# A change to a kernel

A Trainium2 kernel in raw Bass for eight cores. Each change is traced through the code before it is run; then its result is given, and at the end why.

## The kernel

This version passes the check below. Parts that the changes do not touch are left out, as marked.

~~~python
from contextlib import ExitStack
import numpy as np
import concourse.bass as bass
from concourse import mybir
F32 = mybir.dt.float32
F32R = mybir.dt.float32r
BF16 = mybir.dt.bfloat16
I32 = mybir.dt.int32
ALU = mybir.AluOpType
ACT = mybir.ActivationFunctionType
AX = mybir.AxisListType
CORES = 8
P = 128
BATCH, SEQ, D = 4, 512, 512
SHARERS = CORES // BATCH
KC = D // P
QT = SEQ // P
OWN = P // SHARERS
OWN_SEQ = SEQ // SHARERS
OT = OWN_SEQ // P
HEADS, HD = 32, 16
# ... lines 22 to 29 left out
UH = 4
UNITS = HEADS // UH
CH = P // HD
CHUNKS = HEADS // CH
STACKS = 5
PARTS = 3
# ... lines 36 to 38 left out
USED = MAX0 + PARTS
V0 = 64
KV_COLS = V0 + HD
GATED = E0 * R0 + E0
PICKED = Z1 + A1
# ... lines 44 to 55 left out
    at = {g: iter(steps) for g in "AB"}
# ... lines 57 to 63 left out
class Attention:
    def __init__(self, tag, own_k, width, groups, half, pieces, done_with, first, alone, buffers, views=None):
        self.first, self.alone, self.buffers = first, alone, buffers
        self.tag, self.own_k, self.width, self.half = tag, own_k, width, half
        self.queries = width * QT
        self.rows = self.queries // P
# ... lines 70 to 80 left out
        self.at = {item: i for i, item in enumerate(order)}
        self.max_at = {item: i for i, item in enumerate(x for x in order if x[0] == "A")}
    def keys(self, g):
        qt = self.groups[g][0]
        return (qt + 1) * P * (QT // self.rows)
ATT0 = Attention(
    "m_", False, P,
    [(0, (0, 1, 2, 3)), (1, (0, 1)), (1, (2, 3))] + [(qt, (j,)) for qt in (2, 3) for j in range(UH)], 5,
    [(0, (0, 1)), (0, (2, 3)), (1, (1, 2)), (1, (3,)), (2, (2, 3)), (3, (3,))], (2, 4, 5, 6), 4, 3, 3)
ATT1 = Attention(
    "h_", True, OWN,
    [(0, (0, 1)), (0, (2, 3))] + [(1, (j,)) for j in range(UH)], 4,
    [(kt, (0, 1, 2, 3)) for kt in range(QT)],
    (1, 2, 3, 4), 6, 4, 2, (2, 2, 4, 4))
def macaron(nc, w, out):
# ... lines 96 to 108 left out
    with ctx:
        x = sb("x", [P, QT, D])
        act_high, act_low = split("act", [P, KC, SEQ])
        ident, identb = sb("ident", [P, P]), sb("identb", [P, P], BF16)
# ... lines 113 to 120 left out
        w_b1 = sb("w_b1", [Z1 + 1, D])
        gate_b = sb("gate_b", [P, A1])
        b_qk1 = sb("b_qk1", [P, 2 * CHUNKS])
        b_o1 = sb("b_o1", [P, D])
        b_v1 = sb("b_v1", [P, CHUNKS])
        sums = sb("sums", [P, 2, SEQ // HD])
        neg_max = sb("neg_max", [P, QT, UH])
        nm_parts = sb("nm_parts", [P, PARTS * UH * QT], BF16)
        nm_rest = sb("nm_rest", [P, QT, UH])
        nm_rows = sb("nm_rows", [PARTS * UH * QT, P], BF16)
        key_parts = sb("key_parts", [1, 3, SEQ], BF16)
        slope, slope_rest = sb("slope", [HEADS, 2, HD]), sb("slope_rest", [HEADS, 1])
        slope_parts = sb("slope_parts", [HEADS, PARTS], BF16)
        rest = sb("rest", [P, SEQ])
        number8 = sb("number8", [P, E0])
        mx, pick = sb("mx", [P, QT]), sb("pick", [P, QT])
        hit, gate = sb("hit", [P, QT, E0]), sb("gate", [P, QT, E0])
# ... lines 138 to 140 left out
        def shared(first, then):
            made = []
            sizes = [sum((2 if t == BF16 else 4) * int(np.prod(s[1:])) for _, s, t in each) for each in (first, then)]
            with ExitStack() as c:
                made.append([sb(n, s, t, c) for n, s, t in first])
            with ExitStack() as c:
                made.append([sb(n, s, t, c) for n, s, t in then])
            sb(first[0][0] + "_place", [P, max(sizes) // 4])
            return made
        def pair(name, shape):
            return [(name + "_high", shape, F32R), (name + "_low", shape, F32R)]
        full = [P, KC, D]
        (w_ar0, w_b0), (x_own,) = shared([("w_ar0", [P, KC, GATED], F32), ("w_b0", [P, D], F32)],
# ... lines 154 to 160 stand in the diff
        (key_rows, v_first, vv0, k_parts0, slope_rows), (vv1,) = shared(
            [("key_rows", [4, SEQ], F32), ("v_first", [KV_COLS, SEQ], F32), ("vv0", [P, QT, HD, 2], F32),
             ("k_parts0", [HD, TERMS, SEQ], BF16), ("slope_rows", [HEADS, TERMS, SEQ], BF16)],
            [("vv1", [P, QT, HEADS, HD, 2], F32)])
        (q0, kv0, o0), kv1 = shared([("w_q0", full, F32), ("w_kv0", [P, KC, KV_COLS], F32), ("w_o0", full, F32)],
                                    pair("w_v1", full) + pair("w_k1", full))
        w_v1, w_k1 = kv1[0:2], kv1[2:4]
        half_w = [P, KC, D // 2]
        first, then = shared(
            pair("w_q0", full) + pair("w_kv0", [P, KC, KV_COLS])
            + [("Qs0", [USED, STACKS, UH, SEQ], BF16)] + pair("w_o0", full)
            + [("staged", half_w, F32)] + pair("cut", half_w),
            pair("w_base", full) + [("gap", [P, D + P], F32)]
            + [("Qs1", [USED, STACKS, UH, OWN_SEQ], BF16), ("Ks1", [USED, STACKS, UH, SEQ], BF16)] + pair("w_q1", full))
# ... lines 175 to 183 left out
        (lora_a, lora_b), (o_raw,) = shared([("lora_a", [P, D], F32), ("lora_b", [P, D], F32)], [("o_raw", [P, 2, SEQ], F32)])
        (rout,), (wzT,) = shared([("rout", [E1, D], F32)], [("wzT", [Z1 + 1, QT, P], F32)])
# ... lines 186 to 188 left out
        Y = [ps(f"Y{t}", [P, 512]) for t in range(QT)]
        pS = [ps(f"S{i}", [P, 2, 512]) for i in range(2)]
        Z = [pS[t // 2][:, t % 2, :] for t in range(QT)]
        turning, pO = Y[0:3], Y[3]
        slope_dram = dram("slope_terms", (TERMS, HEADS, SEQ), BF16)
        inv_dram = {"m_": dram("inv0", (CHUNKS, CH, SEQ)), "h_": dram("inv1", (CHUNKS, CH, OWN_SEQ))}
        cut_dram = {n: dram(n + "_cut", (2, P, KC, D)) for n in ("w_q1", "w_o1")}
# ... lines 196 to 207 left out
        ln_names = "s_ln xhat xt_ready xt_high "
        F = {"a_": sems("ab_", ln_names + "up_done s_gate wh_done wt_ready wt_done y_ready x_done"),
             "c_": sems("cd_", ln_names + "xt_low z_ready s_gate s_mix lg_done ex_done wz_done wt_ready wt_done y_ready x_done"),
             "p_": sems("pq_", ln_names + "xt_low v_ready v_done")}
        F.update({"b_": F["a_"], "d_": F["c_"], "q_": F["p_"]})
        def nth(tag, t):
            return t + 1 + (QT if tag in ("b_", "d_", "q_") else 0)
# ... lines 215 to 221 stand in the diff
            AT[at.tag] = s
        HEAD0 = [("Q", 0), ("K", 0)] + [("Q", c) for c in range(1, CHUNKS)]
        HEAD1 = [(kind, c) for c in range(CHUNKS) for kind in "KQ"]
        BANKS0 = [Z[0], Z[3], Z[1], Z[2], Y[3]]
        BANKS1 = [Z[0], Z[2], Z[1], Z[3], Y[3], Z[2], Z[3], Y[3]]
        BANK_BEFORE1 = {5: 1, 6: 3, 7: 4}
        START = steps_of("a_", FFN0) + steps_of("p_", ("ln", "T"))
# ... lines 229 to 233 left out
        def tile_of(t):
            return slice(t * P, (t + 1) * P)
        def x_of(tag):
            return x_own if tag == "d_" else x
        def head_items(at):
            return HEAD1 if at.own_k else HEAD0
        def head_bank(at, i):
            return (BANKS1 if at.own_k else BANKS0)[i]
        Q_TERMS, K_TERMS = ((0, 3, 5), (1, 4), (2,)), ((0, 1, 2), (3, 4), (5,))
        def term_slots(at, kind, c):
            if not at.own_k and kind == "K":
                return k_parts0
            parts = q_parts0 if not at.own_k else q_parts1 if kind == "Q" else k_parts1
            return parts[:, TERMS * (c % at.buffers):TERMS * (c % at.buffers + 1)]
        def term(at, kind, c, i):
            return term_slots(at, kind, c)[:, i, 0:at.queries if kind == "Q" else SEQ]
# ... lines 250 to 252 left out
        def scores_view(at, i):
            kt, members = at.pieces[i]
            buf, wide = pS[i % 2], at.queries - kt * at.width
            if not at.own_k:
# ... lines 257 to 261 left out
        def probs_of(at, kt, members):
            if not at.own_k:
                return probs[kt % 2][:, (members[0] - kt) * UH * P:(members[-1] + 1 - kt) * UH * P].rearrange("p (b w) -> p b w", w=UH * P)
            wide = at.queries - kt * at.width
            view = probs[kt % 2][:, 0:UH * wide].rearrange("p (j w) -> p j w", w=wide)
            each = at.views[kt]
            return view if each == len(members) else view.rearrange("p (i j) w -> p i j w", j=each)
        def probs_for(at, kt, j):
            wide = at.queries - kt * at.width
            if at.own_k:
                return probs[kt % 2][:, j * wide:(j + 1) * wide]
            return probs[kt % 2][:, 0:UH * wide].rearrange("p (b j w) -> p b j w", j=UH, w=P)[:, :, j, :]
# ... lines 274 to 279 left out
        def stack_loaded(eng, at, n):
            eng.wait_ge(AT[at.tag]["slopes_in"], 16)
            eng.wait_ge(AT[at.tag]["loaded"][n % STACKS], (UH + n // STACKS * (UH + 1)) * 16)
            if at.own_k:
                eng.wait_ge(AT[at.tag]["keys_loaded"][n % STACKS], (n // STACKS + 1) * UH * 16)
# ... lines 285 to 290 left out
        def load_heads(eng, at, n, kind, stack, out_sem):
            for j in range(UH):
                slots = term_slots(at, kind, n // 2)
                eng.dma_start(stack[0:SLOPE0, n % STACKS, j, :], slots[(n % 2) * UH + j::CH]).then_inc(out_sem, 16)
        def queries(at, n):
            return (Qs1 if at.own_k else Qs0)[:, n % STACKS]
        def keys(at, n, j, rows, cols):
            return Ks1[0:rows, n % STACKS, j, cols] if at.own_k else k_all[0:rows, cols]
        with nc.Block() as block:
            @block.tensor
            def _(pe):
                def products(dst, factors, start=True, stop=True):
                    for i, (a, b) in enumerate(factors):
                        last = pe.matmul(dst, a, b, start=start and i == 0, stop=stop and i == len(factors) - 1)
                    return last
# ... lines 306 to 311 left out
                def act_cols(cols):
                    return lambda k: (act_high[:, k, cols], act_low[:, k, cols])
                def keep_busy(count):
                    for _ in range(count):
                        pe.matmul(Z[3].rearrange("p (k q) -> p k q", q=P), identb[:],
                                  identb[:].unsqueeze(1).broadcast_to([P, 512 // P, P]), start=True, stop=True)
                def turn_rows(tag, t):
                    s = F[tag]
                    keep_busy(BUSY.get((tag, "T", t), 0))
                    pe.wait_ge(s["xhat"], nth(tag, t))
                    for k in range(KC):
                        last = pe.transpose(Y[t][:, k * P:(k + 1) * P], xhat[:, t, k * P:(k + 1) * P], ident[:])
                    last.then_inc(s["xt_ready"], 1)
                def up(tag, t):
# ... lines 326 to 329 left out
                    products(Y[t][:, 0:GATED], [(xT[:, k, tile_of(t)], w_ar0[:, k, :]) for k in range(KC)]
                             ).then_inc(s["up_done"], 1)
                def turn_gated(tag, t):
                    s = F[tag]
                    pe.wait_ge(s["wh_done"], nth(tag, t))
                    pe.transpose(Y[t][:, 0:P], wh[:, t, :], ident[:]).then_inc(s["wt_ready"], 1)
# ... lines 336 to 352 left out
                def turn_mixed(tag, t):
                    s = F[tag]
                    pe.wait_ge(s["wz_done"], nth(tag, t))
                    pe.transpose(Z[t][0:Z1, 0:P], wz[:, t, :], ident[:]).then_inc(s["wt_ready"], 1)
# ... lines 357 to 360 left out
                def values_of_tile(tag, t):
# ... lines 362 to 366 left out
                    products(Y[t][:], thrice(act_cols(tile_of(t)), lambda k: (w_v1[0][:, k, :], w_v1[1][:, k, :]))
                             ).then_inc(s["v_ready"], 1)
                def output(at, t, chunks):
                    s, weights = AT[at.tag], w_o1 if at.own_k else w_o0
                    pe.wait_ge(s["norm_done"], chunks[-1] + 1 + (t if chunks[-1] == CHUNKS - 1 else 0))
                    if chunks[0] == 0:
                        if t == QT - 1:
                            pe.wait_ge(s["o_done"], UNITS)
                        if t == 0:
                            for item in at.items[-TURNS:]:
                                item_read(pe, at, item)
                            if at.own_k:
                                pe.wait_ge(cut_in["w_o1"], 2 * KC * 16)
                            else:
                                pe.wait_ge(high0, 3)
                                pe.wait_ge(low0, 2 + CHUNKS)
                    last = products(Y[t][:], thrice(act_cols(tile_of(t)), lambda k: (weights[0][:, k, :], weights[1][:, k, :]), chunks),
                                    start=chunks[0] == 0, stop=chunks[-1] == CHUNKS - 1)
                    if chunks[-1] == CHUNKS - 1:
                        last.then_inc(s["out_done"], 1)
                run = {"T": turn_rows, "up": up, "down": down, "z": low_rank, "base": base, "experts": experts, "V": values_of_tile}
                def step(tag, name, tiles):
                    for t in tiles:
                        if name == "turn":
                            (turn_gated if tag in ("a_", "b_") else turn_mixed)(tag, t)
                        elif name == "out":
                            output(ATT0 if tag == "m_" else ATT1, t, range(CHUNKS - 1, CHUNKS))
                        elif name in run:
                            run[name](tag, t)
                def project(at, i, kind, c, tokens=slice(0, SEQ)):
                    s = AT[at.tag]
                    cols = slice(c * P, (c + 1) * P)
                    if not at.own_k:
                        weights = w_kv0 if kind == "K" else w_q0
                        cols = slice(0, KV_COLS) if kind == "K" else cols
                    else:
                        weights = w_k1 if kind == "K" else w_q1
                    if at.own_k and kind == "Q":
                        moving = lambda k: tuple(a[:, k, :].rearrange("p (t q) -> p t q", q=P)[:, :, 0:OWN] for a in (act_high, act_low))
                        tokens = slice(0, at.queries)
                    else:
                        moving = lambda k: (act_high[:, k, tokens], act_low[:, k, tokens])
                    if at.own_k and i in BANK_BEFORE1:
                        pe.wait_ge(s["rest_done"], BANK_BEFORE1[i] + 1)
                    last = products(head_bank(at, i)[0:cols.stop - cols.start, tokens],
                                    thrice(lambda k: (weights[0][:, k, cols], weights[1][:, k, cols]), moving))
                    if tokens.stop == (at.queries if kind == "Q" else SEQ):
                        last.then_inc(s["proj"], 1)
                def max_scores(at, n, lo, hi):
                    s = AT[at.tag]
                    for g in range(lo, hi):
# ... lines 418 to 423 left out
                        wide, mask = at.keys(g), causal_own if at.own_k else causal
                        masked = SHARERS * P if at.own_k else P
                        view = turning[at.at[item] % 3][:, 0:len(heads) * wide].rearrange("p (h k) -> p h k", k=wide)
                        for i, j in enumerate(heads):
                            pe.matmul(view[:, i, :], queries(at, n)[0:MAX0, j, tile_of(qt)],
                                      keys(at, n, j, MAX0, slice(0, wide)), start=i == 0, stop=False)
                        pe.matmul(view[:, :, wide - masked:wide], identb[:],
                                  mask[:].unsqueeze(1).broadcast_to([P, len(heads), masked]),
                                  start=False, stop=True).then_inc(s["ready"], 1)
                def max_rows(at, n):
# ... lines 434 to 436 left out
                    rows = PARTS * UH * at.rows
                    pe.matmul(turning[at.at[item] % TURNS][0:rows, 0:P], nm_parts[:, 0:rows], identb[:], start=True, stop=True
                              ).then_inc(s["ready"], 1)
                def scores(at, n, i):
# ... lines 441 to 446 left out
                    if at.own_k:
                        each, wide = at.views[kt], at.queries - kt * at.width
                        for a in range(0, len(members), each):
                            bank = pS[i % 2][:, a // each, 0:each * wide].rearrange("p (j w) -> p j w", w=wide)
                            for b in range(each):
                                j = members[a + b]
                                pe.matmul(bank[:, b, :], keys(at, n, j, USED, tile_of(kt)), queries(at, n)[:, j, kt * at.width:at.queries],
                                          start=b == 0, stop=False)
                            last = pe.matmul(bank[:, :, 0:at.width], identb[:],
                                             causal_t[:, 0:at.width].unsqueeze(1).broadcast_to([P, each, at.width]),
                                             start=False, stop=True)
                    else:
                        for b, qt in enumerate(members):
                            bank = pS[i % 2][:, b, :].rearrange("p (j w) -> p j w", w=P)
                            last = pe.matmul(bank, keys(at, n, 0, USED, tile_of(kt)), queries(at, n)[:, :, tile_of(qt)],
                                             start=True, stop=qt != kt)
                            if qt == kt:
                                last = pe.matmul(bank, identb[:], causal_t[:].unsqueeze(1).broadcast_to([P, UH, P]), start=False, stop=True)
                    last.then_inc(s["s_ready"], 1)
                def values(at, n, kt):
# ... lines 467 to 470 left out
                    if kt == 0 and n == 0:
                        pe.wait_ge(s["rest_done"], len(head_items(at)))
                    for j in range(UH):
                        v = (vv1[:, kt, n * UH + j] if at.own_k else vv0[:, kt]).rearrange("p d s -> p (d s)")
                        last = pe.matmul(pO[32 * j:32 * (j + 1), kt * at.width:at.queries], v, probs_for(at, kt, j),
                                         start=kt == 0, stop=kt == QT - 1)
                    last.then_inc(s["pv_done"], 1)
# ... lines 478 to 487 stand in the diff
                    max_scores(at, 1, 0, at.half)
                    for n in range(UNITS):
                        ahead, after = n + 1 < UNITS, n + 2 < UNITS
                        two = NP - QT
                        scores(at, n, 0)
                        if n == 0:
                            pe.wait_ge(s["rest_done"], len(head_items(at)) - 1)
                            if not at.own_k:
                                pe.wait_ge(s["v_read"], 1)
# ... lines 497 to 524 left out
                            max_scores(at, n + 2, 2, at.half)
                        if not ahead:
                            for t in range(2, at.rows - 1):
                                output(at, t, range(EARLY))
                        values(at, n, 3)
                    pe.wait_ge(s["exp_done"], UNITS * NP)
                    gather(at, UNITS - 2)
                    for t in range(at.rows):
# ... lines 533 to 538 stand in the diff
                        pe.matmul(Y[0][:, k * PICKED:k * PICKED + Z1], lora_a[:, k * P:(k + 1) * P],
                                  sel_er[:].rearrange("p a r -> p (a r)"), start=k == 0, stop=True, skip_group_check=True)
                        last = pe.matmul(Y[0][:, k * PICKED + Z1:(k + 1) * PICKED], rout[:, k * P:(k + 1) * P], sel_e16[:],
                                         start=False, stop=True, skip_group_check=True)
                    last.then_inc(picked, 1)
                    pe.matmul(Y[1][0:Z1, :], sel_er[:].rearrange("p a r -> p (a r)"), lora_b[:], start=True, stop=True).then_inc(picked, 1)
                    pe.matmul(Y[2][:, 0:A1], bias_bc[:], sel_e16[:], start=True, stop=True).then_inc(picked, 1)
                def project_group(tiles):
# ... lines 547 to 564 left out
                pe.wait_ge(low0, 1 + CHUNKS)
# ... lines 566 to 568 left out
                pe.wait_ge(s["v_in"], 1)
                for t in range(QT):
                    last = pe.transpose(Z[3][:, t * HD:(t + 1) * HD],
                                        v_first[V0:KV_COLS, tile_of(t)], ident[V0:KV_COLS, V0:KV_COLS])
                last.then_inc(s["v_ready"], 1)
                pe.wait_ge(s["kv_in"], 16)
# ... lines 575 to 594 left out
                for i, (kind, c) in enumerate(HEAD1):
# ... lines 596 to 603 left out
                    project(ATT1, i, kind, c, slice(first_half.stop, SEQ) if i in EARLY_KEYS else slice(0, SEQ))
# ... lines 605 to 608 left out
            def _(act):
                def take_rows(tag, t):
                    s = F[tag]
                    act.wait_ge(s["xt_ready"], nth(tag, t))
                    act.copy((xT if tag in ("a_", "b_") else act_high)[:, :, tile_of(t)],
                             Y[t][:].rearrange("p (k q) -> p k q", k=KC)).then_inc(s["xt_high"], 1)
                def take_turned(tag, t):
                    s = F[tag]
                    act.wait_ge(s["wt_ready"], nth(tag, t))
                    if tag in ("a_", "b_"):
                        act.copy(whT[:, t, :], Y[t][:, 0:P]).then_inc(s["wt_done"], 1)
                    else:
                        act.copy(wzT[0:Z1, t, :], Z[t][0:Z1, 0:P]).then_inc(s["wt_done"], 1)
                def take_values(tag, t):
                    s = F[tag]
                    act.wait_ge(s["v_ready"], t + 1)
                    act.copy(vv1[:, t, :, :, 0], Y[t][:].rearrange("p (h d) -> p h d", h=HEADS)).then_inc(s["v_done"], 1)
# ... lines 626 to 635 left out
                def high(at, i):
                    s, (kind, c) = AT[at.tag], head_items(at)[i]
                    rows, wide = slice(0, HD if kind == "K" and not at.own_k else P), at.queries if kind == "Q" else SEQ
                    act.wait_ge(s["proj"], i + 1)
                    if c >= at.buffers:
                        for n in (2 * (c - at.buffers), 2 * (c - at.buffers) + 1):
                            if kind == "Q":
                                act.wait_ge(s["loaded"][n], UH * 16)
                            else:
                                act.wait_ge(s["keys_loaded"][n], UH * 16)
                    dst, src = term(at, kind, c, (Q_TERMS if kind == "Q" else K_TERMS)[0][0]), head_bank(at, i)[rows, 0:wide]
                    if at.own_k:
                        col = c + (CHUNKS if kind == "K" else 0)
                        act.activation(dst, src, ACT.Identity, bias=b_qk1[:, col:col + 1]).then_inc(s["hi_done"], 1)
                    else:
                        act.copy(dst, src).then_inc(s["hi_done"], 1)
                def high_again(at, i):
# ... lines 653 to 655 left out
                    act.copy(again(at, kind, c), h.unsqueeze(1).broadcast_to([h.shape[0], 2, h.shape[1]]))
                def middle(at, i):
# ... lines 658 to 660 left out
                    act.copy(m, rest[0:m.shape[0], 0:m.shape[1]]).then_inc(s["mid_done"], 1)
                def middle_again(at, i):
# ... lines 663 to 665 left out
                    act.copy(term(at, kind, c, two), term(at, kind, c, one)).then_inc(s["again_done"], 1)
                def take_picked():
                    act.wait_ge(picked, 1)
                    act.copy(w_z1[0][:].rearrange("p k m -> p (k m)"), Y[0][:, 0:KC * PICKED]).then_inc(pick_read, 1)
                    act.wait_ge(picked, 2)
                    act.copy(w_b1[0:Z1, :], Y[1][0:Z1, :]).then_inc(pick_read, 1)
                    act.wait_ge(picked, 3)
                    act.copy(gate_b[:], Y[2][:, 0:A1]).then_inc(pick_read, 1)
                def copy_max(at, n):
# ... lines 675 to 678 left out
                    rows = PARTS * UH * at.rows
                    act.copy(nm_rows[0:rows, :], turning[at.at[("M", n)] % TURNS][0:rows, 0:P]).then_inc(s["rows_out"], 1)
# ... lines 681 to 687 left out
                def units(at):
                    s, NP = AT[at.tag], len(at.pieces)
                    for n in range(UNITS):
                        for i in range(NP - 2):
                            exps(at, n, i)
                        if n + 1 < UNITS:
                            copy_max(at, n + 1)
                        exps(at, n, NP - 2)
                        exps(at, n, NP - 1)
                        if n >= 2:
# ... lines 698 to 703 stand in the diff
                        for i, (m, (h, _)) in enumerate(((kv0, w_kv0), (q0, w_q0))):
                            act.wait_ge(got_raw0[i], 16)
                            act.copy(h[:], m[:]).then_inc(high0, 1)
                    if tag == "select":
                        act.wait_ge(s_pick, 1)
                        act.activation(lprior[:], prior[:], ACT.Ln).then_inc(prior_log, 1)
                s = AT["m_"]
# ... lines 711 to 717 left out
                act.copy(v_first[V0:KV_COLS, :], head_bank(ATT0, 1)[V0:KV_COLS, :]).then_inc(s["v_in"], 1)
# ... lines 719 to 748 left out
            def _(dve):
                V_SCALE = (1024.0 / 27.0) ** 2
                LN = 9
                def norm(tag, tiles):
                    s, G = F[tag], len(tiles)
                    base = (nth(tag, tiles[0]) - 1) * LN
                    def each(i, op):
                        for j, t in enumerate(tiles):
# ... lines 757 to 759 left out
                    def statistics(t, v, y, a):
                        if tag == "a_":
                            dve.wait_ge(got_x[t], 16)
                        elif tag in ("b_", "d_"):
                            dve.wait_ge(AT["m_" if tag == "b_" else "h_"]["x_done"], t + 1)
                        else:
                            before = {"p_": "a_", "c_": "b_", "q_": "c_"}[tag]
                            dve.wait_ge(F[before]["x_done"], nth(before, t))
# ... lines 768 to 770 left out
                    each(2, lambda t, v, y, a: dve.tensor_scalar(v, mean_var[:, t, 1:2], EPS, V_SCALE, ALU.add, ALU.mult))
                    each(3, lambda t, v, y, a: dve.tensor_scalar(y.bitcast(I32), v.bitcast(I32), -0.5, RSQRT_MAGIC + SIGN_BIT,
                                                                 ALU.mult, ALU.add))
                    each(4, lambda t, v, y, a: dve.scalar_tensor_tensor(a, y, v, y, ALU.mult, ALU.mult))
                    each(5, lambda t, v, y, a: dve.scalar_tensor_tensor(a, a, -10.0 / 3.0, a, ALU.add, ALU.mult))
                    each(6, lambda t, v, y, a: dve.scalar_tensor_tensor(y, a, 5.0, y, ALU.add, ALU.mult))
                    each(7, lambda t, v, y, a: dve.scalar_tensor_tensor(a, y, v, y, ALU.mult, ALU.mult))
                    each(8, lambda t, v, y, a: dve.scalar_tensor_tensor(y, a, -64.0 / 3.0, y, ALU.add, ALU.mult))
                    for j, t in enumerate(tiles):
                        dve.wait_ge(s["s_ln"], base + (LN - 1) * G + j + 1)
                        dve.tensor_scalar(xhat[:, t, :], x_of(tag)[:, t, :], mean_var[:, t, 0:1], ln_y[:, t:t + 1],
                                          ALU.subtract, ALU.mult).then_inc(s["xhat"], 1)
                def low_rows(tag, tiles):
# ... lines 784 to 786 left out
                    for t in tiles:
                        dve.wait_ge(s["xt_high"], nth(tag, t))
                        dve.tensor_tensor(act_low[:, :, tile_of(t)], Y[t][:].rearrange("p (k q) -> p k q", k=KC),
                                          act_high[:, :, tile_of(t)].bitcast(F32), ALU.subtract).then_inc(s["xt_low"], 1)
                def route(tag, tiles):
                    s, G = F[tag], len(tiles)
                    base = 4 * (nth(tag, tiles[0]) - 1)
                    def each(i, op):
                        for j, t in enumerate(tiles):
# ... lines 796 to 801 left out
                    each(1, lambda t, lo, m, p: dve.scalar_tensor_tensor(hit[:, t, :], lo, m, number8[:], ALU.is_ge, ALU.mult))
                    each(2, lambda t, lo, m, p: dve.tensor_reduce(p, hit[:, t, :], AX.X, ALU.min))
                    each(3, lambda t, lo, m, p: dve.tensor_scalar(gate[:, t, :], number8[:], p, m, ALU.is_equal, ALU.mult))
                    each(4, lambda t, lo, m, p: dve.tensor_tensor(wh[:, t, :].rearrange("p (e r) -> p e r", e=E0),
                                                                  Y[t][:, 0:E0 * R0].rearrange("p (e r) -> p e r", e=E0),
                                                                  gate[:, t, :].unsqueeze(2).broadcast_to([P, E0, R0]), ALU.mult))
                def add_half(tag, tiles):
                    s = F[tag]
                    for t in tiles:
                        xt = x_of(tag)[:, t, :]
                        dve.wait_ge(s["y_ready"], nth(tag, t))
                        dve.scalar_tensor_tensor(xt, Y[t][:], 0.5, xt, ALU.mult, ALU.add).then_inc(s["x_done"], 1)
                def logits(tag, tiles):
                    s = F[tag]
                    for t in tiles:
                        dve.wait_ge(s["z_ready"], nth(tag, t))
                        dve.tensor_tensor(lg[:, t, :], Z[t][:, Z1:PICKED], gate_b[:], ALU.add).then_inc(s["s_gate"], 1)
# ... lines 819 to 821 left out
                def mix(tag, tiles):
                    s, G = F[tag], len(tiles)
                    base = 2 * (nth(tag, tiles[0]) - 1)
                    for t in tiles:
                        dve.wait_ge(s["ex_done"], nth(tag, t))
                        dve.reciprocal(rs[:, t:t + 1], sm[:, t:t + 1]).then_inc(s["s_mix"], 1)
                    for j, t in enumerate(tiles):
                        dve.wait_ge(s["s_mix"], base + j + 1)
                        dve.tensor_scalar(al[:, t, :], ex[:, t, :], rs[:, t:t + 1], 2.0, ALU.mult, ALU.mult).then_inc(s["s_mix"], 1)
                    for j, t in enumerate(tiles):
                        dve.wait_ge(s["s_mix"], base + G + j + 1)
                        dve.tensor_tensor(wz[:, t, :].rearrange("p (a r) -> p a r", a=A1),
                                          Z[t][:, 0:Z1].rearrange("p (a r) -> p a r", a=A1),
                                          al[:, t, :].unsqueeze(2).broadcast_to([P, A1, R1]), ALU.mult).then_inc(s["wz_done"], 1)
                def add_output(tag, tiles):
                    s = AT[tag]
                    for t in tiles:
                        xt = (x_own if tag == "h_" else x)[:, t, :]
                        dve.wait_ge(s["out_done"], t + 1)
                        if tag == "h_":
                            dve.wait_ge(s["s_bias"], t + 1)
                        dve.tensor_tensor(xt, Y[t][:], xt, ALU.add).then_inc(s["x_done"], 1)
# ... lines 844 to 846 left out
                def low(at, i):
# ... lines 848 to 850 left out
                    rows, wide = slice(0, h.shape[0]), h.shape[1]
                    src, left = head_bank(at, i)[rows, 0:wide], rest[rows, 0:wide]
# ... lines 853 to 855 left out
                    if at.own_k:
                        col = c + (CHUNKS if kind == "K" else 0)
                        dve.scalar_tensor_tensor(left, src, b_qk1[:, col:col + 1], h, ALU.add, ALU.subtract).then_inc(s["rest_done"], 1)
                    else:
                        dve.tensor_tensor(left, src, h, ALU.subtract).then_inc(s["rest_done"], 1)
                    if i < at.alone:
                        dve.tensor_copy(again(at, kind, c), h.unsqueeze(1).broadcast_to([rows.stop, 2, wide]))
# ... lines 863 to 877 left out
                def split_max(at, n):
                    s = AT[at.tag]
                    parts = nm_parts[:, 0:PARTS * UH * at.rows].rearrange("p (i h t) -> p i t h", i=PARTS, h=UH)
                    found, left = neg_max[:, 0:at.rows, :], nm_rest[:, 0:at.rows, :]
# ... lines 882 to 891 left out
                def normalise_rest(at):
                    for t in range(at.rows // 2, at.rows):
                        normalise_last(at, t)
                def invert_sums(at, c):
                    s = AT[at.tag]
                    for i in range(2):
                        dve.wait_ge(s["packed"][i], (c + 1) * 32)
                    view = sums[:, c % 2, 0:at.queries // HD]
                    dve.reciprocal(view, view).then_inc(s["inverted"], 1)
# ... lines 901 to 907 stand in the diff
                        dve.wait_ge(s["s_norm"], k + 2)
                        dve.scalar_tensor_tensor(l, o, b_v1[:, c:c + 1], h.bitcast(F32), ALU.add, ALU.subtract).then_inc(s["norm_done"], 1)
                    else:
                        dve.tensor_copy(h, o).then_inc(s["s_norm"], 1)
                        dve.wait_ge(s["s_norm"], k + 2)
                        dve.tensor_tensor(l, o, h.bitcast(F32), ALU.subtract).then_inc(s["norm_done"], 1)
# ... lines 914 to 926 stand in the diff
                    split_max(at, 0)
                    if not at.own_k:
                        dve.wait_ge(s["v_ready"], 1)
                        dve.tensor_copy(vv0[:, :, :, 0], Z[3][:, 0:QT * HD].rearrange("p (t d) -> p t d", t=QT)).then_inc(s["v_read"], 1)
                    for i in range(4, len(head_items(at))):
                        low(at, i)
                    maxima(at, 1, 0, at.half)
                    for n in range(UNITS):
# ... lines 935 to 938 left out
                            invert_sums(at, n // 2 - 1)
                        if at.own_k and 2 <= n < 2 + OT:
                            if n == 2:
                                dve.wait_ge(own_in, QT * 16)
                            xt = x_own[:, n - 2, :]
                            dve.tensor_tensor(xt, xt, b_o1[:], ALU.add).then_inc(s["s_bias"], 1)
                        if n + 2 < UNITS:
# ... lines 946 to 951 stand in the diff
                    ins.then_inc(s_pick, 1)
                    dve.wait_ge(s_pick, k)
                def picks_first():
                    dve.wait_ge(got_raw1, 7 * 16)
                    dve.wait_ge(iotas, 3)
                    one(1, dve.tensor_scalar(prior[:], prior[:], 1e-12, None, ALU.add))
                    one(2, dve.tensor_copy(act_f[:], act_i[:]))
                    one(3, dve.tensor_scalar(act_n[:], act_f[:], 0.0, float(E1), ALU.is_lt, ALU.mult))
# ... lines 960 to 963 left out
                def picks_rest():
# ... lines 965 to 969 left out
                    one(12, dve.tensor_tensor(sel_er[:], sel_e[:].unsqueeze(2).broadcast_to([P, A1, R1]),
                                              sel_r[:].unsqueeze(1).broadcast_to([P, A1, R1]), ALU.mult))
# ... lines 972 to 974 left out
                    one(15, dve.tensor_scalar(bias_bc[:], ones16[:], rb[:, 0:1], None, ALU.mult))
                    one(16, dve.memset(wzT[Z1:Z1 + 1, :, :], 1.0))
                def query_weights_low(c):
                    cols = slice(c * P, (c + 1) * P)
                    dve.wait_ge(high0, 2)
                    dve.tensor_tensor(w_q0[1][:, :, cols], q0[:, :, cols], w_q0[0][:, :, cols].bitcast(F32), ALU.subtract).then_inc(low0, 1)
# ... lines 981 to 1001 left out
                dve.tensor_scalar(causal[:], pos_row[:, 0:P], pos_col[:, 0:1], MASKED, ALU.is_gt, ALU.mult).then_inc(masks, 1)
                dve.tensor_scalar(causal_t[:], pos_row[:, 0:P], pos_col[:, 0:1], MASKED, ALU.is_lt, ALU.mult).then_inc(masks, 1)
                dve.tensor_scalar(causal_own[:], pos_row[:], pos_col[:, 1:2], MASKED, ALU.is_gt, ALU.mult).then_inc(masks, 1)
# ... lines 1005 to 1021 left out
            def _(pool):
                places = {"w_v1": w_v1, "w_k1": w_k1, "w_base": w_base}
                def half_cols(i):
                    return slice(HALVES[i][1] * (D // 2), (HALVES[i][1] + 1) * (D // 2))
                def load_half(i):
                    pool.dma_start(staged[:], w[HALVES[i][0]].rearrange("(c p) m -> p c m", p=P)[:, :, half_cols(i)]).then_inc(got_staged, 16)
                def split_half(i):
                    name, cols = HALVES[i][0], half_cols(i)
                    cuts = sum(n not in places for n, _ in HALVES[:i])
                    if name in places:
                        h, l = (p[:, :, cols] for p in places[name])
# ... lines 1033 to 1039 left out
                    for k in range(KC):
                        last = pool.tensor_copy(h[:, k], staged[:, k])
                    last.then_inc(split1, 1)
                    pool.wait_ge(split1, 2 * i + 1)
                    for k in range(KC):
                        last = pool.tensor_tensor(l[:, k], staged[:, k], h[:, k].bitcast(F32), ALU.subtract)
                    last.then_inc(split1, 1)
# ... lines 1047 to 1049 left out
                    if name not in places:
                        for p in range(2):
                            pool.dma_start(cut_dram[name][p, :, :, cols], cut[p][:].bitcast(F32)).then_inc(cut_stored, 16)
                pool.memset(ident[:], 0.0).then_inc(zeroed, 1)
# ... lines 1054 to 1058 left out
                for m in (ident, identb):
# ... lines 1060 to 1079 left out
                pool.tensor_copy(slope_rows[:].rearrange("h (k i) t -> h k i t", i=PARTS),
                                 slope_parts[:].unsqueeze(1).unsqueeze(3).broadcast_to([HEADS, TERMS // PARTS, PARTS, SEQ])
# ... lines 1082 to 1085 left out
                for k in range(KC):
                    last = pool.tensor_copy(w_o0[0][:, k], o0[:, k])
                last.then_inc(high0, 1)
                pool.wait_ge(high0, 3)
                for k in range(KC):
                    for half in (slice(0, D // 2), slice(D // 2, D)):
                        last = pool.tensor_tensor(w_o0[1][:, k, half], o0[:, k, half], w_o0[0][:, k, half].bitcast(F32), ALU.subtract)
                last.then_inc(low0, 1)
                pool.wait_ge(low0, 2 + CHUNKS)
                for i in range(len(HALVES)):
                    split_half(i)
                pool.wait_ge(AT["m_"]["out_done"], QT)
                for t in range(QT):
                    pool.memset(vv1[:, t, :, :, 1], 1.0).then_inc(ones_in, 1)
                for n in range(UNITS):
                    terms_done(pool, ATT1, HEAD1.index(("K", n // 2)))
                    if n == 0:
                        pool.wait_ge(AT["m_"]["out_done"], QT)
# ... lines 1104 to 1106 left out
            def _(sp):
                def chunks(name):
                    return w[name].rearrange("(c p) m -> p c m", p=P)
                def load_stack(at, n):
                    s, stack = AT[at.tag], Qs1 if at.own_k else Qs0
# ... lines 1112 to 1114 left out
                    if n >= STACKS:
                        sp.dma_start(stack[SLOPE0:MAX0, n % STACKS], slope_dram[:, n * UH:(n + 1) * UH, 0:at.queries]
                                     ).then_inc(s["loaded"][n % STACKS], 16)
                def load_slopes(at):
                    stack = (Qs1 if at.own_k else Qs0)[SLOPE0:MAX0]
                    sp.dma_start(stack.rearrange("k n j t -> k (n j) t"), slope_dram[:, 0:STACKS * UH, 0:at.queries]
                                 ).then_inc(AT[at.tag]["slopes_in"], 16)
                def load_max(at, n):
                    s, rows = AT[at.tag], PARTS * UH * at.rows
                    sp.wait_ge(s["rows_out"], n + 1)
                    sp.dma_start(queries(at, n)[MAX0:USED, :, :], nm_rows[0:rows, :]).then_inc(s["max_in"], 16)
                def pack(at, n):
                    s, c, r = AT[at.tag], n // 2, (n % 2) * UH * HD
                    rows = slice(r, r + UH * HD)
                    if n % 2 == 0 and c >= 2:
                        sp.wait_ge(s["norm_done"], c - 1)
                        sp.wait_ge(s["inv_out"], (c - 1) * 16)
                    sp.wait_ge(s["o_done"], n + 1)
                    sp.dma_start(sums[rows, c % 2, 0:at.queries // HD], o_raw[1:P:2 * HD, n % 2, 0:at.queries]
                                 ).then_inc(s["packed"][n % 2], 16)
                    sp.dma_start(oT[rows, c % 2, 0:at.queries], o_raw[0:P:2, n % 2, 0:at.queries]).then_inc(s["packed"][n % 2], 16)
                def store_inverses(at, c):
                    s = AT[at.tag]
                    sp.wait_ge(s["inverted"], c + 1)
                    sp.dma_start(inv_dram[at.tag][c].rearrange("h (d q) -> (h d) q", d=HD), sums[:, c % 2, 0:at.queries // HD]
                                 ).then_inc(s["inv_out"], 16)
                def load_inverses(at, c):
                    s = AT[at.tag]
# ... lines 1143 to 1149 stand in the diff
                    for n in range(UNITS):
                        if n + 1 < UNITS:
                            load_max(at, n + 1)
                        if n % 2 == 0 and n >= 2:
                            store_inverses(at, n // 2 - 1)
                            load_inverses(at, n // 2 - 1)
                        if at.own_k and 1 <= n <= KC:
# ... lines 1157 to 1161 left out
                        if n // 2 < CHUNKS - 1:
# ... lines 1163 to 1173 left out
                for k in range(2):
                    sp.dma_start(slope[:, k, :], w["slopes"][:, k, :, 0:HD]).then_inc(got_slope, 16)
# ... lines 1176 to 1189 left out
                for k in range(3):
                    sp.dma_start(k_all[SLOPE0 + k * PARTS:SLOPE0 + (k + 1) * PARTS, :],
                                 key_parts[:, k:k + 1, :].broadcast_to([1, PARTS, SEQ])).then_inc(keys_in, 16)
# ... lines 1193 to 1199 left out
                sp.dma_start(k_all[0:SLOPE0, :], k_parts0[:]).then_inc(s["kv_in"], 16)
# ... lines 1201 to 1203 left out
                sp.wait_ge(s["out_done"], QT)
# ... lines 1205 to 1208 left out
                sp.dma_start(Ks1[SLOPE0:USED].rearrange("k n j t -> k (n j) t"),
                             k_all[SLOPE0:USED, :].unsqueeze(1).broadcast_to([USED - SLOPE0, STACKS * UH, SEQ])).then_inc(keys1_in, 16)
                load_slopes(ATT1)
                for t in range(QT):
                    sp.wait_ge(F["c_"]["x_done"], t + 1)
# ... lines 1214 to 1217 left out
                for t in range(OT):
                    sp.wait_ge(F["d_"]["x_done"], nth("d_", t))
                    sp.dma_start(out[t], x_own[:, t, :]).then_inc(stored, 16)
                sp.wait_ge(stored, OT * 16)
HALVES = [("w_q1", 0), ("w_v1", 0), ("w_q1", 1), ("w_v1", 1), ("w_o1", 0), ("w_k1", 0), ("w_o1", 1), ("w_k1", 1),
# ... lines 1223 to 1225 left out
def kernel(**inputs):
# ... lines 1227 to 1229 left out
    def by_dim(m):
        return m.reshape(*m.shape[:-1], CHUNKS, CH, HD).swapaxes(-1, -2).reshape(m.shape)
# ... lines 1232 to 1234 left out
    slopes = (HD ** 0.5 * 2.0 ** (-0.25 * np.arange(1, HEADS + 1))).astype(np.float32)
    hi = (slopes.view(np.uint32) & np.uint32(0xFFFFF000)).view(np.float32)
    same = {
        "ar0": np.concatenate([g["L0_ffn_A"].reshape(E0 * R0, D).T, g["L0_ffn_route_w"].T], axis=1),
        "b0": g["L0_ffn_Bw"].transpose(0, 2, 1).reshape(E0 * R0, D),
        "wq0": by_dim(g["L0_attn_Wq"]),
        "wkv0": np.concatenate([kv[:, :HD]] * 3 + [np.zeros_like(kv[:, :HD]), kv[:, HD:]], axis=1),
        "wo0": g["L0_attn_Wo"],
        "w_q1": by_dim(wqkv[:, :D]),
        "w_k1": by_dim(wqkv[:, D:2 * D]),
        "w_v1": wqkv[:, 2 * D:],
        "w_o1": g["L1_attn_w_out"].T,
        "bqk1": np.concatenate([by_dim(b_qkv[:D]), by_dim(b_qkv[D:2 * D])]).reshape(2 * CHUNKS, P).T,
        "bv1": b_qkv[2 * D:].reshape(CHUNKS, P).T,
# ... lines 1249 to 1251 left out
        "lora_a": g["L1_ffn_lora_A"].reshape(E1 * R1, D),
        "lora_b": g["L1_ffn_lora_B"].transpose(0, 2, 1).reshape(E1 * R1, D),
# ... lines 1254 to 1280 left out
    rows = np.stack([r.results[c]["out_x"] for c in range(CORES)]).reshape(BATCH, SHARERS, QT, OWN, D)
    return np.ascontiguousarray(rows.transpose(0, 2, 1, 3, 4).reshape(BATCH, SEQ, D))
~~~

## The check

Each version is built for the chip and then run in the instruction-level simulator with its race detector on. The run must end, and the outputs must be finite and agree with the reference within bounds. A version can fail by a data race, a semaphore race, a deadlock, NaN or inf, wrong values, a read of memory that it has not written, or a refusal by the build. The simulator fills memory that was never written with NaN and refuses most reads of bytes that still belong to an earlier tile. The race detector takes semaphore waits and drains, with what follows from them, as order. Queue order serves between TensorE's matmuls and transposes, except in the row-tile case below; on another engine it does not order a compute instruction's write after an earlier compute instruction's read, whatever the distance. It also counts as data races, when nothing orders them, two engines on one PSUM bank and 32-partition quadrant, reads included; two matmuls from different row tiles of one tiling mode into one bank and quadrant; and two Pool instructions in which different Q7 cores both read or both write the same 16 partitions, the cores being counted from each operand's start partition. A wait on an engine's compute instruction covers its earlier compute instructions. Most reads of SBUF or PSUM bytes last written under another tensor's name are refused, padding included.

## Change 1, to the kernel above

~~~diff
--- before.py
+++ after.py
@@ -154,7 +154,7 @@
                                          [("x_own", [P, OT, D], F32)])
         (q_parts0,), (q_parts1, k_parts1) = shared([("q_parts0", [P, 3 * TERMS, SEQ], BF16)],
                                                    [("q_parts1", [P, 2 * TERMS, OWN_SEQ], BF16), ("k_parts1", [P, 2 * TERMS, SEQ], BF16)])
-        (xhat,), (oT, den) = shared([("xhat", [P, QT, D], F32)], [("oT", [P, 2, SEQ], F32), ("den", [P, 2, SEQ], F32)])
+        (xhat,), (oT, den, last_inv) = shared([("xhat", [P, QT, D], F32)], [("oT", [P, 2, SEQ], F32), ("den", [P, SEQ], F32), ("last_inv", [P, QT, P], F32)])
         (xT, wh, whT), probs = shared([("xT", [P, KC, SEQ], F32), ("wh", [P, QT, E0 * R0], F32), ("whT", [P, QT, P], F32)],
                                       [("probs0", [P, UH * SEQ], F32), ("probs1", [P, UH * (SEQ - P)], F32)])
         k_all = sb("k_all", [USED, SEQ], BF16)
@@ -215,7 +215,7 @@
         AT = {}
         for at in (ATT0, ATT1):
             s = sems(at.tag, "proj hi_done rest_done mid_done lo_done again_done ready bank_read s_split max_split rows_out max_in slopes_in s_ready exp_done pv_done o_done "
-                             "gathered inverted inv_out inv_in norm_done s_norm out_done x_done " + ("s_bias" if at.own_k else "kv_in v_in v_ready v_read"))
+                             "gathered turned_sums last_inverted last_wide spread inverted inv_out inv_in norm_done s_norm out_done x_done " + ("s_bias" if at.own_k else "kv_in v_in v_ready v_read"))
             s["keys_loaded"] = [sem(f"{at.tag}keys_loaded{i}") for i in range(STACKS if at.own_k else 0)]
             s["loaded"] = [sem(f"{at.tag}loaded{i}") for i in range(STACKS)]
             s["packed"] = [sem(f"{at.tag}packed{i}") for i in range(2)]
@@ -478,10 +478,17 @@
                 def gather(at, n):
                     s, r = AT[at.tag], (n % 2) * UH * HD
                     pe.wait_ge(s["o_done"], n + 1)
-                    for i, bank in enumerate(Z[0:2]):
-                        last = pe.matmul(bank[r:r + UH * HD, 0:at.queries], ident[:, i:P:2], o_raw[:, n % 2, 0:at.queries],
-                                         start=True, stop=True)
-                    last.then_inc(s["gathered"], 1)
+                    for t in range(at.rows):
+                        last = pe.matmul(Z[1][:, t * CH + (n % 2) * UH:t * CH + (n % 2 + 1) * UH], o_raw[:, n % 2, tile_of(t)],
+                                         ident[:, 1:P:2 * HD], start=True, stop=True)
+                    last.then_inc(s["turned_sums"], 1)
+                    pe.matmul(Z[0][r:r + UH * HD, 0:at.queries], ident[:, 0:P:2], o_raw[:, n % 2, 0:at.queries],
+                              start=True, stop=True).then_inc(s["gathered"], 1)
+                def spread_inverses(at):
+                    s = AT[at.tag]
+                    for t in range(at.rows):
+                        pe.wait_ge(s["last_wide"], t + 1)
+                        pe.transpose(Z[2][:, tile_of(t)], last_inv[:, t, :], ident[:]).then_inc(s["spread"], 1)
                 def units(at):
                     G, NP, s = len(at.groups), len(at.pieces), AT[at.tag]
                     mid = (at.half + G + 1) // 2
@@ -533,6 +540,8 @@
                         output(at, t, range(EARLY if t < max(2, at.rows - 1) else 0, CHUNKS - 1))
                         if t == 0:
                             gather(at, UNITS - 1)
+                        if t == 1:
+                            spread_inverses(at)
                 def pick_active():
                     pe.wait_ge(s_pick, PICKS)
                     for k in range(KC):
@@ -698,6 +707,10 @@
                             act.wait_ge(s["packed"][n % 2], (n // 2) * 32)
                         act.wait_ge(s["pv_done"], (n + 1) * QT)
                         act.copy(o_raw[:, n % 2, 0:at.queries], pO[:, 0:at.queries]).then_inc(s["o_done"], 1)
+                    act.wait_ge(s["last_inverted"], 1)
+                    for t in range(at.rows):
+                        act.copy(last_inv[:, t, :].rearrange("p (h d) -> p h d", h=CH),
+                                 hit[:, t, :].unsqueeze(2).broadcast_to([P, CH, HD])).then_inc(s["last_wide"], 1)
                 for (tag, name), tiles in merged(START, GROUPS, START_ORDER):
                     step(tag, name, tiles)
                     if tag == "cut":
@@ -901,7 +914,7 @@
                 def normalise(at, c, src, cols, inverses, k):
                     s, o = AT[at.tag], oT[:, c % 2, cols]
                     h, l = act_high[:, c, cols], act_low[:, c, cols]
-                    dve.tensor_tensor(o, src, den[:, inverses, cols], ALU.mult).then_inc(s["s_norm"], 1)
+                    dve.tensor_tensor(o, src, inverses, ALU.mult).then_inc(s["s_norm"], 1)
                     dve.wait_ge(s["s_norm"], k + 1)
                     if at.own_k:
                         dve.tensor_scalar(h, o, b_v1[:, c:c + 1], None, ALU.add).then_inc(s["s_norm"], 1)
@@ -914,13 +927,17 @@
                 def normalise_chunk(at, c):
                     dve.wait_ge(AT[at.tag]["inv_in"], (c + 1) * 16)
                     cols = slice(0, at.queries)
-                    normalise(at, c, oT[:, c % 2, cols], cols, 0, 2 * c)
+                    normalise(at, c, oT[:, c % 2, cols], cols, den[:, cols], 2 * c)
                 def normalise_last(at, t):
-                    s, c, k, cols = AT[at.tag], CHUNKS - 1, 2 * (CHUNKS - 1) + 3 * t, tile_of(t)
+                    s, c, cols = AT[at.tag], CHUNKS - 1, tile_of(t)
                     dve.wait_ge(s["gathered"], 2)
-                    dve.reciprocal(den[:, 1, cols], Z[1][:, cols]).then_inc(s["s_norm"], 1)
-                    dve.wait_ge(s["s_norm"], k + 1)
-                    normalise(at, c, Z[0][:, cols], cols, 1, k + 1)
+                    dve.wait_ge(s["spread"], t + 1)
+                    normalise(at, c, Z[0][:, cols], cols, Z[2][:, cols], 2 * (c + t))
+                def invert_last(at):
+                    s = AT[at.tag]
+                    dve.wait_ge(s["turned_sums"], 2)
+                    dve.reciprocal(hit[:, 0:at.rows, :], Z[1][:, 0:at.rows * CH].rearrange("p (t h) -> p t h", h=CH)
+                                   ).then_inc(s["last_inverted"], 1)
                 def units(at):
                     G, s = len(at.groups), AT[at.tag]
                     maxima(at, 0, 0, G)
@@ -946,6 +963,7 @@
                             maxima(at, n + 2, 0, at.half)
                         if n % 2 == 1 and n >= 3:
                             normalise_chunk(at, (n - 3) // 2)
+                    invert_last(at)
                     for t in range(at.rows // 2):
                         normalise_last(at, t)
                 def one(k, ins):
@@ -1143,7 +1161,7 @@
                     sp.wait_ge(s["inv_out"], (c + 1) * 16)
                     if c:
                         sp.wait_ge(s["norm_done"], c)
-                    sp.dma_start(den[:, 0, 0:at.queries], inv_dram[at.tag][c].unsqueeze(1).broadcast_to([CH, HD, at.queries])
+                    sp.dma_start(den[:, 0:at.queries], inv_dram[at.tag][c].unsqueeze(1).broadcast_to([CH, HD, at.queries])
                                  ).then_inc(s["inv_in"], 16)
                 def units(at):
                     load_max(at, 0)
~~~

### Trace

1. Hunks in order.
- `den` shrinks from `[P, 2, SEQ]` to `[P, SEQ]`, and `last_inv` `[P, QT, P]` joins it over the `xhat` place.
- Five semaphores are named. One of them, `gathered`, was already there; the new ones are `turned_sums`, `last_inverted`, `last_wide` and `spread`.
- `gather` writes token-major sums to Z[1] and values to Z[0]. `spread_inverses` transposes `last_inv` into Z[2].
- PE `units` calls `spread_inverses` at t == 1.
- ACT widens `hit` into `last_inv` after the last unit.
- `normalise` takes an access pattern as its inverses. `normalise_chunk` passes `den`.
- `normalise_last` passes `Z[2][:, cols]`. `invert_last` writes `hit`, and DVE `units` calls it.
- `load_inverses` writes the new `den` shape.

2. Space and names. The old second list held oT 4096 B and den 4096 B. The new one holds 4096 + 2048 + 2048 B, so the total is the same 8192 B as `xhat`. `last_inv` lies over bytes 6144 to 8191, which is tile 3 of `xhat`. Its first read is the PE transpose of tile t, and `pe.wait_ge(s["last_wide"], t + 1)` puts it after the ACT write of that tile under that name. All 128 elements are written, as CH 8 times HD 16. This closes.

3. New `gather` with real numbers, ATT0, rows 4. For n = 6, t = 0..3 the outputs are Z[1] columns t*8 to t*8+4. For n = 7 they are t*8+4 to t*8+8. The stationary operand is 128 by 128 of `o_raw`, and the moving one is `ident[:, 1:P:32]`, columns 1, 33, 65, 97. The result is [128 tokens, 4 heads]. Each start clears the bank's bits only, and nothing accumulates, so earlier columns keep their data. The Trainium skill's PSUM page states that only bits are cleared. Z[0] rows 0..63 then 64..127 come from `ident[:, 0:P:2]`, which has 64 columns. Shapes agree.

4. Can Z[0] to Z[2] still be under scores? `pe.wait_ge(s["exp_done"], UNITS * NP)` stands before the first gather, so ACT has finished reading both pS buffers. Z[2] is written later still, at t == 1. That closes for earlier score readers.

5. `invert_last` waits for `turned_sums` 2, which is one increment per gather, and both gathers have then completed. It reads Z[1] columns 0..31 and writes `hit[:, 0:4, :]`. With 8 experts in `number8`'s width, the view (t h) has h = 8. One PSUM input, SBUF output: legal. ACT waits for `last_inverted` 1 before it reads `hit`. A later route rewriting `hit` comes after DVE's `spread` 4, which follows ACT's reads through `last_wide`.

6. Is there a waiting cycle? The PE runs output(0, ...) on chunks up to 2, gather(7), output(1, ...) and then the spread. Those outputs need norm_done 3, and `normalise_chunk` for chunk 2 runs at n = 7, before `invert_last`. gather(7) needs o_done 8, which ACT raises before it waits for `last_inverted`. ACT then raises `last_wide` 1..4, the PE raises `spread` 1..4, and DVE goes on. For ATT1, rows = 2 and t == 1 still occurs. No cycle appears in the printed lines.

7. Counts of `s_norm`. Chunks 0..2 give 6. `normalise_last(t)` passes k = 2 * (3 + t): 6, 8, 10, 12, and each call adds two increments. The waits k + 1 and k + 2 match. `gathered` 2 comes from one increment per gather. The transposed layout has rows h*16+d, as the old broadcast `[CH, HD, queries]` had.

8. Operands of the changed multiply. In `normalise_last` the call is `normalise(at, c, Z[0][:, cols], cols, Z[2][:, cols], 2 * (c + t))`, and inside stands `dve.tensor_tensor(o, src, inverses, ALU.mult)`. `src` is Z[0], which is `pS[0][:, 0, :]`. `inverses` is Z[2], which is `pS[1][:, 0, :]`. Both are PSUM tensors. Before, the second was `den`, in SBUF. Does any rule admit two? The Trainium skill's PSUM page says that a VectorE instruction may take at most one tensor input from PSUM; the chip reads the second as zeros. The exceptions, pointer scalars and the match pairs, do not cover a `tensor_tensor`. `Z[2][:, cols]` is 128 columns wide, so it is a tensor input. The operand pair is illegal for both ATT0 and ATT1, on every schedule. `normalise_chunk` has oT and `den`, both SBUF, and is legal.

9. Bank sharing on Z[2]. DVE's first `normalise_last(0)` waits for `spread` 1 and then reads Z[2] columns 0..127. The PE waits only for `last_wide` 2 before it writes Z[2] columns 128..255, in the same bank and all four quadrants. ACT raises `last_wide` 2 without any wait on DVE. Does another semaphore join them? `gathered` 2 and `spread` 1 both precede the PE's second transpose, and no PE wait between transposes concerns DVE. The read of tile 0 and the write of tile 1 are thus unordered, which the check counts as a bank conflict. ATT1, with tiles 0 and 1, has the same pair.

10. `load_inverses` writes the single `den` after norm_done c, so the previous chunk's multiply has finished. `normalise_last` no longer writes `den`, and nothing new meets that DMA.

11. Weighing. Two faults stand: a two-PSUM-input `tensor_tensor`, certain and visible from operand memories when the instruction is made, and a Z[2] bank conflict that only the simulated run can report. If the operand rule is enforced at build, it is met first. Should the build let the pair through, the bank conflict is the next thing met. The forecast is a refusal at build, with the data race as the main alternative.

Verdict before the run: the build refuses it (chance of passing: 3 in 100).

### Result

The version was refused by the build.

~~~text
AssertionError: tensor_tensor: in0 and in1 cannot both be in PSUM; an instruction reads at most one non-scalar input from PSUM (copy one to SBUF first)
  line 1027, in _: units(ATT0)
  line 968, in units: normalise_last(at, t)
  line 935, in normalise_last: normalise(at, c, Z[0][:, cols], cols, Z[2][:, cols], 2 * (c + t))
  line 917, in normalise: dve.tensor_tensor(o, src, inverses, ALU.mult).then_inc(s["s_norm"], 1)
~~~

## Trying a fix

Step 8 found this fault: in0 of the message is `Z[0][:, cols]` and in1 is `Z[2][:, cols]`, which line 935 hands to line 917. The spread inverses need a stop in SBUF. Step 9's conflict on Z[2] stands beside it, so DVE must also await every transpose.

~~~diff
--- before.py
+++ after.py
@@ -930,8 +930,10 @@
                     normalise(at, c, oT[:, c % 2, cols], cols, den[:, cols], 2 * c)
                 def normalise_last(at, t):
-                    s, c, cols = AT[at.tag], CHUNKS - 1, tile_of(t)
+                    s, c, k, cols = AT[at.tag], CHUNKS - 1, 2 * (CHUNKS - 1) + 3 * t, tile_of(t)
                     dve.wait_ge(s["gathered"], 2)
-                    dve.wait_ge(s["spread"], t + 1)
-                    normalise(at, c, Z[0][:, cols], cols, Z[2][:, cols], 2 * (c + t))
+                    dve.wait_ge(s["spread"], at.rows)
+                    dve.tensor_copy(den[:, cols], Z[2][:, cols]).then_inc(s["s_norm"], 1)
+                    dve.wait_ge(s["s_norm"], k + 1)
+                    normalise(at, c, Z[0][:, cols], cols, den[:, cols], k + 1)
                 def invert_last(at):
                     s = AT[at.tag]
~~~

Each DVE instruction now has one PSUM input. Chunk 2's multiply has finished with `den`, and no later inverse load appears in the printed lines. The `s_norm` base becomes 6 + 3t, since the copy adds one count. Waiting for `spread` at `at.rows` separates all PE writes of Z[2] from DVE reads without a cycle. The main risk is a left-out user of Z[2], `hit` or the `xhat` place. Chance of passing: 85 in 100.

The patched version passed the check.

The run confirms the patch as a whole; the copy and the wider wait were not tested apart, and the patched version was not run on a chip. The patch cures the fault. "Each DVE instruction now has one PSUM input" is too wide: at most one, and `normalise_chunk` has none. "No later inverse load" holds only within one attention: ATT1's `load_inverses` writes `den` again, and the order of its first load after ATT0's reads rests partly on left-out lines. DVE now waits for every transpose before it reads any tile, and each tile gains a copy. One wide copy into `den`, after `invert_last` and the wait for `spread` at `at.rows`, with the `s_norm` counts adjusted, should also do; it was not run.

## Why change 1 failed

The rule that decides the case is the build's limit of one non-scalar PSUM input per instruction, which the Trainium skill's PSUM page also gives for VectorE. Before the change the reciprocals went from Z[1] into `den`, in SBUF, so the multiply read only its values from PSUM.

Step 9's pair falls under a second rule: two engines may not use one bank and quadrant unordered, even at different columns. No run reported it.

On a chip. The build refuses this version, so no program exists and nothing reaches a chip.

The trace in hindsight. Step 8 decided it, from the operands' memories. Step 5 took 8 for the width `E0`, whose definition is left out. The build got past that `hit` view before it refused the multiply, and the patched version keeps it. Step 5 also says too much of `turned_sums` 2: it shows that both gathers' sums are in Z[1], not that the second gather has completed. The second gather's matmul into Z[0] is issued after that increment, and `gathered` 2 covers it.

Step 9's bank conflict on Z[2] was not run alone, because the build stopped first. The code supports it: DVE reads tile 0 after `spread` 1 while the PE may write tile 1 after `last_wide` 2. Step 9's words "without any wait on DVE" are too wide: ACT waits for `last_inverted`, which DVE raises, but that comes before DVE's read of Z[2] and does not order the pair. In the patched version `dve.wait_ge(s["spread"], at.rows)` waits for 4 in ATT0 and 2 in ATT1, so every transpose into the bank ends before DVE reads it.

Step 7's counts hold for the failing version. In the patched version the base is 6, 9, 12 and 15 for the four tiles of ATT0. `normalise_last` writes `den` again, so step 10's remark on that no longer applies. The waits on `s_norm` order the first copy after chunk 2's multiply.

To carry over. When a change replaces a VectorE operand held in SBUF by a PSUM view, check the memory of the other tensor input at every call of the shared helper. If the PE fills that bank tile by tile, also check that each read is ordered against every PE write to the same bank and quadrant, for example by a wait for the last write.
